# A change to a kernel

A Trainium2 kernel in raw Bass. Each change is traced through the code before it is run; then its result is given, and at the end why.

## The inputs

The reference program's inputs, by name, type and shape:

~~~text
x: float32 [6250, 128]
src: int32 [106250]
dst: int32 [106250]
edge_attr_64: float32 [106250, 64]
L0_gnn_W1: float32 [3, 128, 256]
L0_gnn_b1: float32 [3, 256]
L0_gnn_gamma: float32 [3, 256]
L0_gnn_beta: float32 [3, 256]
L0_gnn_W2: float32 [3, 256, 128]
L0_gnn_b2: float32 [3, 128]
L1_gnn_nw0: float32 [64, 128]
L1_gnn_ew0: float32 [64, 64]
L1_gnn_fnw0: float32 [128, 128]
L1_gnn_fnb0: float32 [128]
L1_gnn_few0: float32 [128, 128]
L1_gnn_feb0: float32 [128]
L1_gnn_g0: float32 [128]
L1_gnn_b0: float32 [128]
L1_gnn_nw1: float32 [64, 128]
L1_gnn_ew1: float32 [64, 128]
L1_gnn_fnw1: float32 [128, 128]
L1_gnn_fnb1: float32 [128]
L1_gnn_few1: float32 [128, 128]
L1_gnn_feb1: float32 [128]
L1_gnn_g1: float32 [128]
L1_gnn_b1: float32 [128]
L1_gnn_nw2: float32 [64, 128]
L1_gnn_ew2: float32 [64, 128]
L1_gnn_fnw2: float32 [128, 128]
L1_gnn_fnb2: float32 [128]
L1_gnn_few2: float32 [128, 128]
L1_gnn_feb2: float32 [128]
L1_gnn_g2: float32 [128]
L1_gnn_b2: float32 [128]
~~~

## The kernel

This version passes the check below. Parts that the changes do not touch are left out, as marked.

~~~python
from contextlib import ExitStack
import concourse.bass as bass
from concourse import mybir
F32, I32, BF16 = mybir.dt.float32, mybir.dt.int32, mybir.dt.bfloat16
ALU = mybir.AluOpType
ACT = mybir.ActivationFunctionType
AX = mybir.AxisListType.X
N, E, D, DE, HID, HALF = 6250, 106250, 128, 64, 256, 64
ROW = D + HALF
L = 3
P = 128
TILE = 125
# ... lines 13 to 15 left out
J = 4
GE = P * J
NG = -(-E // GE)
LAST = E - (NG - 1) * GE
W = P // 3
WW = 2 * W
NP = N + WW
GT = NG // 2
RING = 8
NPAIR, SLOTS = NG // 2, RING // 2
# ... lines 26 to 28 left out
HC = 31 * RING
BEHIND = 3 * RING
DONE = RING + 9
NHC = (NG - BEHIND) // RING
REST = (N - NHC * HC) // 3
# ... lines 34 to 36 left out
        self.base, self.off = base, off
# ... lines 38 to 54 left out
def wait(e, sem, i, m=1, c=None):
    v = i.times(m, m if c is None else c)
    if not isinstance(v, int) or v > 0:
        e.wait_ge(sem, v)
def gnn_kernel(nc, a, out):
    with ExitStack() as ctx:
# ... lines 61 to 74 left out
        acc = sb("acc", [P, 2, NP])
# ... lines 76 to 87 left out
        onehot = sb("onehot", [P, RING, J, P])
# ... lines 89 to 104 left out
        ident = sb("ident", [P, P])
        iota_w = sb("iota_w", [P, WW])
# ... lines 107 to 128 left out
        ps = [ctx.enter_context(nc.psum_tensor(f"ps{i}", [P, 512], F32)) for i in range(8)]
# ... lines 130 to 134 left out
        def by_node(v):
# ... lines 136 to 145 left out
        def by_sixteens(e, to, of, done):
            e.dma_start(to[0:SPLIT], of[0:SPLIT]).then_inc(done, 16)
            e.dma_start(to[SPLIT:TILE], of[SPLIT:TILE]).then_inc(done, 16)
        def begin(e, S):
            e.sem_inc(S("issued"), 1)
# ... lines 151 to 153 left out
        def setup_pool(e, S):
            e.memset(ident[:, :], 1.0).then_inc(S("const"), 1)
# ... lines 156 to 224 left out
        def shift_pe(e, S):
            e.wait_ge(S("max_col"), 1)
            e.transpose(ps[2][0:1, 0:P], small[:, 11:12], ident[:, :]).then_inc(S("max_row"), 1)
# ... lines 228 to 241 left out
        def row_stats(e, S, rows, i, t=None):
# ... lines 243 to 247 left out
        def row_scales(e, S):
# ... lines 249 to 261 left out
            then(e.tensor_scalar(var, var, 1.0 / D, EPS, ALU.mult, ALU.add))
            then(e.tensor_tensor(sc[0:TILE, :], var, diff, ALU.add))
# ... lines 264 to 273 left out
        def normalized(e, rows, i, to):
            for k in range(2):
                t = 2 * i.off + k
                if i.base is None:
                    src, s1, s2 = rows[:, t, :], sc[0:TILE, t:t + 1], sh[0:TILE, t:t + 1]
                else:
                    q = bass.ds(i.times(2, k), 1)
                    src = rows[:, q, :].rearrange("p o d -> p (o d)")
                    s1, s2 = sc[0:TILE, q], sh[0:TILE, q]
                ins = e.activation(to[:, k, :], src, ACT.Relu, bias=s2, scale=s1)
            return ins
        def setup_phase():
            TILES = 2 * NCH
            PART = TILES // 5
# ... lines 288 to 293 left out
            def sync(e, S):
# ... lines 295 to 297 left out
                e.dma_start(start_i, a["starts"].broadcast_to([P, NG])).then_inc(S("indices"), 16)
# ... lines 299 to 315 left out
            def dve(e, S):
                for k in range(5):
                    at = slice(k * PART, (k + 1) * PART)
                    e.wait_ge(S(f"x{k}"), 32)
                    e.tensor_reduce(xmax[0:TILE, at], x_rows[:, at, :], AX, ALU.max).then_inc(S("xmax"), 1)
# ... lines 321 to 327 left out
                e.tensor_tensor(xmax[0:TILE, :], xmax[0:TILE, :], sh[0:TILE, :], ALU.add).then_inc(S("xmax"), 1)
# ... lines 329 to 334 left out
                for i in range(STEPS):
                    n = len(tiles(i)) * TILE
                    e.wait_ge(S("turn"), i + 1)
                    e.tensor_copy(in_order(xT[:, i * STEP * TILE:i * STEP * TILE + n]), by_node(ps[4 + i % 4][:, 0:n])).then_inc(S("xT"), 1)
            def act(e, S):
                for k in range(5):
                    at = slice(k * PART, (k + 1) * PART)
                    by_sixteens(e, x_rows[:, at, :], a["x"][:, k * PART * D:(k + 1) * PART * D].rearrange("p (t d) -> p t d", d=D), S(f"x{k}"))
# ... lines 343 to 351 left out
            def pe(e, S):
                e.wait_ge(S("const"), 6)
                for i in range(STEPS):
                    if i == 4:
                        e.wait_ge(S("worst"), 1)
                        e.transpose(ps[0][0:1, 0:P], small[:, 8:9], ident[:, :]).then_inc(S("worst_row"), 1)
# ... lines 358 to 361 left out
                    for k in range(len(tiles(i))):
                        ins = e.transpose(ps[4 + i % 4][:, k * TILE:(k + 1) * TILE], hrow[i % 4][:, k, :], ident[0:TILE, 0:TILE])
# ... lines 364 to 369 left out
        def node_general(who, e, S):
            if who == "dve":
                def step(i):
                    q = acc[:, 0, cols(i)]
                    e.reciprocal(q, acc[:, 0, cols(i)]).then_inc(S("quot"), 1)
                    wait(e, S("quot"), i, 3, 1)
                    e.tensor_tensor(q, q, acc[:, 1, cols(i)], ALU.mult).then_inc(S("quot"), 1)
                    wait(e, S("quot"), i, 3, 2)
                    e.tensor_tensor(q, q, xT[:, cols(i)], ALU.add).then_inc(S("quot"), 1)
# ... lines 379 to 417 left out
        def all_gather(name, jobs):
            def step(e, S, g):
                for table, dst, idx in jobs:
                    for j in range(J):
                        e.indirect_dma_start(out=dst[:, j, :], out_offset=None, in_=table,
                                             in_offset=bass.IndirectOffsetOnAxis(ap=idx[:, j:j + 1], axis=0)
# ... lines 424 to 434 left out
        def turn_rows(bank, rows, width=P):
            def step(e, S, g):
                for j in range(J):
                    e.transpose(bank[0:width, j * P:(j + 1) * P], rows[:, j, :], ident[:, :])
            return step
        def few0_of(e, bank, t, e0T):
            to = bank[:, :].rearrange("p (h t a q) -> p t h a q", h=2, t=2, a=2)[:, t, :, :, :]
            return e.matmul(to, few0_e[t][:, :], e0T.rearrange("p (h a) q -> p h a q", a=2), start=True, stop=True)
        def edges_general(attr, term):
            m, ex_m, exps = work[:, 0, :], work[:, 1:3, :], work[:, 1, :]
            eaT = work[:, 3, 0:2 * P]
            e0T = work[0:HALF, 5, :]
            er = ring[:, 1, :, 2 * D:2 * D + HALF]
            term_out = spare[:, 0, :]
            def maxima(e, S, g):
                e.tensor_scalar(m, ps[0][:, :], EPS_MSG, None, ALU.add)
                e.drain()
                serial(e, lambda c, d: e.tensor_tensor(greatest[:, d], greatest[:, d], m[:, c], ALU.max))
            def minus(e, S, g):
                e.tensor_scalar(m, ps[0][:, :], EPS_MSG, None, ALU.add)
# ... lines 455 to 458 left out
            def sums(e, S, g):
                e.tensor_tensor(work[:, 2, :], exps, m, ALU.mult)
                e.drain()
                serial(e, lambda c, d: e.tensor_tensor(acc[:, :, d], acc[:, :, d], ex_m[:, :, c], ALU.add))
# ... lines 463 to 468 left out
            def relu_e0(e, S, g):
                e.tensor_scalar(er, ps[4][:, 0:J * HALF].rearrange("p (j c) -> p j c", j=J), 0.0, None, ALU.max)
# ... lines 471 to 482 left out
            def sum_e0(e, S, g):
                e.tensor_copy(e0T, ps[5][0:HALF, :])
                e.drain()
                serial(e, lambda c, d: e.tensor_tensor(Z0[0:HALF, d], Z0[0:HALF, d], e0T[:, c], ALU.add))
# ... lines 487 to 490 left out
            sweeps = [fetch(0) + [("dve", maxima)],
                      fetch(1) + [("dve", minus), ("act", exp), ("dve", sums)]]
            turned = [("sync", load_attr)]
            if attr:
                sweeps.append(turned + [("pe", first_layer), ("dve", relu_e0), ("sync", take_destinations("all_dst2")),
                                        ("pe", turn_rows(ps[5], er, HALF)), ("dve", sum_e0)])
            if term:
                sweeps.append(turned + [("pe", first_layer_T), ("dve", relu_e0T), ("pe", few_e0), ("act", copy_term),
                                        ("sync", store_term)])
            passes = relay(sweeps)
            def part(who, e, S):
                if who == "dve":
                    e.memset(greatest, 0.0)
                    e.memset(acc[:, 0, :], TINY)
                    e.memset(acc[:, 1, :], 0.0)
# ... lines 506 to 509 left out
        def edge_layers_general():
            X, A, T = work[:, 0, :], work[:, 1, :], work[:, 2, :]
# ... lines 512 to 526 left out
            def both_ends(e, S, g):
                e.tensor_tensor(own[:, :, 0:ROW], own[:, :, 0:ROW], other, ALU.add)
            def add_term(e, S, g):
                e.tensor_tensor(X, X, ps[0][:, :], ALU.add)
            def relu_term(e, S, g):
                e.activation(A, X, ACT.Relu, bias=bias(0, 1))
            def copy(bank, dst):
                return lambda e, S, g: e.tensor_copy(dst, bank[:, :])
            def few(bank, name):
                return lambda e, S, g: e.matmul(bank[:, :], lin[name][:, :], X, start=True, stop=True)
            def relu(bank, l):
                return lambda e, S, g: e.activation(A, bank[:, :], ACT.Relu, bias=bias(l, 1))
            def ew(bank, pair):
                def step(e, S, g):
                    for j in range(J):
                        e.matmul(bank[:, j * P:(j + 1) * P], A[:, j * P:(j + 1) * P], pair[:, :], start=True, stop=True)
                return step
            def by_edge(bank, c0):
                return lambda e, S, g: e.activation(own[:, :, c0:c0 + HALF], bank[:, :].rearrange("p (j c) -> p j c", j=J)[:, :, 0:HALF], ACT.Relu)
            def sums(e, S, g):
                e.tensor_copy(T, ps[6][:, :])
                e.drain()
                lo, hi = slice(0, HALF), slice(HALF, P)
                def add(c, d):
                    e.tensor_tensor(Z1[lo, d], Z1[lo, d], T[lo, c], ALU.add)
                    e.tensor_tensor(Z2[hi, d], Z2[hi, d], T[hi, c], ALU.add)
                serial(e, add)
            return relay([[
# ... lines 555 to 560 left out
                ("pe", turn_rows(ps[3], own[:, :, D:2 * D])), ("dve", copy(ps[3], X)), ("pe", few(ps[4], "few1")), ("act", relu(ps[4], 1)),
                ("pe", ew(ps[5], ew2_pair)), ("act", by_edge(ps[5], ROW + HALF)),
                ("pe", turn_rows(ps[6], own[:, :, ROW:ROW + D])), ("dve", sums)]])
        ALL = "baton all_dst0 all_dst1 all_dst2 all_ea all_term all_cols".split()
        def gathers(e, S, i, table, dst, tag):
            s = i.off % RING
            wait(e, S("idx"), i)
            begin(e, S)
            for j in range(J):
                e.indirect_dma_start(out=dst[:, s, j, :], out_offset=None, in_=table,
                                     in_offset=bass.IndirectOffsetOnAxis(ap=idx_ring[:, s, j:j + 1], axis=0)
                                     ).then_inc(S(f"gather{tag}_{s}"), 16)
        def gathered(e, S, i, tag):
            wait(e, S(f"gather{tag}_{i.off % RING}"), i, 8, 64 - 8 * (i.off % RING))
        def first_indices(e, S):
            for g in range(RING):
                e.activation(idx_ring[:, g, :], src_idx[:, g, :], ACT.Copy).then_inc(S("idx"), 1)
        def next_indices(e, S, i):
# ... lines 579 to 588 stand in the diff
        def edges_phase(layer):
            attr, term = layer == 0, layer == 1
            both = attr or term
            late = 3
            eaT = [work[:, b, :] for b in range(4)]
            pair_rows = ring[:, :, :, :].rearrange("p (b k) j c -> p b (k j) c", k=2)
            er = [pair_rows[:, b, :, 2 * D:2 * D + HALF] for b in range(SLOTS)]
            term_out = [spare[:, 2 * b:2 * b + 2, :] for b in range(2)]
            wide = 2 * D + HALF if attr else 2 * D
            flat = onehot[:, :, :, :].rearrange("p s j w -> p (s j w)")
            hot = [flat[:, b * 2 * J * WW:(b + 1) * 2 * J * WW].rearrange("p (t w) -> p t w", w=WW) for b in range(SLOTS)]
            at = SLOTS * 2 * J * WW
# ... lines 601 to 606 stand in the diff
            def chunk(t, at):
                t = t - at
                c = t - BEHIND // 2
                return c if t.off % SLOTS == 0 and (t.base is not None or 0 <= c.off < NHC * SLOTS) else None
            def part(c):
                return slice(c.times(62), c.times(62) + HC) if c.base is None else bass.ds(c.times(62), HC)
            def pair_of(i):
                return bass.ds(i.times(2), 2)
            def summed(e, S, k):
                if k.base is not None or k.off >= 0:
                    wait(e, S("sums"), k)
            def sync(e, S):
                e.dma_start(params[:, :], a["params"][layer, :, :]).then_inc(S("params"), 16)
                if both:
                    def step(i):
# ... lines 622 to 626 left out
                        if term and (i - 3).inside(NPAIR):
                            k = i - 3
                            wait(e, S("term"), k, 2)
# ... lines 630 to 632 left out
                    pipeline(e, NPAIR, SLOTS, SLOTS, 3, step)
                    if term:
# ... lines 635 to 637 left out
            def pool(e, S):
                def step(i):
                    summed(e, S, i - SLOTS)
                    wait(e, S("idx"), i)
                    begin(e, S)
                    for h in range(2):
                        s = 2 * (i.off % SLOTS) + h
# ... lines 645 to 648 left out
                pipeline(e, NPAIR, SLOTS, SLOTS, 0, step)
            def act(e, S):
                e.activation(idx_ring[:, :, :], src_idx[:, 0:RING, :], ACT.Copy).then_inc(S("idx"), SLOTS)
                e.activation(acc[:, 0, 0:N], xT, ACT.Copy).then_inc(S("kept"), 1)
                def landed(i, h):
                    s = 2 * (i.off % SLOTS) + h
                    wait(e, S(f"gather{layer}_{s}"), i, 16, 64 - 16 * (i.off % SLOTS))
                def step(i):
                    if i.inside(NPAIR):
                        b = i.off % SLOTS
# ... lines 659 to 665 left out
                        if i.base is not None or i.off + SLOTS < NPAIR:
                            e.activation(idx_ring[:, 2 * b:2 * b + 2, :], src_idx[:, bass.ds(i.times(2, RING), 2), :],
                                         ACT.Copy).then_inc(S("idx"), 1)
                    if term and (i - 2).inside(NPAIR):
                        k = i - 2
                        for g in range(2):
# ... lines 672 to 674 left out
                            e.activation(term_out[k.off % 2][:, g, :], ps[4 + g][:, :], ACT.Copy).then_inc(S("term"), 1)
                    if (i - 1).inside(NPAIR):
                        k = i - 1
                        wait(e, S("sums"), k)
                        wait(e, S("turned"), k - 2)
                        e.activation(by_node[k.off % 2], ps[k.off % 2][0:WW, 0:wide], ACT.Copy).then_inc(S("by_node"), 1)
                    c = chunk(i, 3)
                    if c is not None:
                        wait(e, S("W1"), c, 1, SLOTS)
                        for h in range(2):
                            ins = e.activation(hid[:, h, part(c)], ps[6][:, h * 256:h * 256 + HC], ACT.Identity, bias=b1[:, h:h + 1])
                        ins.then_inc(S("hid"), SLOTS)
                pipeline(e, NPAIR, SLOTS, 4 * SLOTS, 3, step)
            def pe(e, S):
                def step(i):
# ... lines 690 to 695 left out
                                           ew0_pair[:, :], start=True, stop=True)
                        ins.then_inc(S("e0"), 1)
                    if term and i.inside(NPAIR):
                        b = i.off % 4
                        wait(e, S(f"ea{b}"), i, 4, 16 - 4 * b)
                        wait(e, S("er"), i - 1)
                        e.matmul(ps[7][:, :], ew0_pair[:, :], eaT[b], start=True, stop=True).then_inc(S("e0"), 1)
                    if (i - 1).inside(NPAIR):
                        k = i - 1
                        b = k.off % SLOTS
                        bank = ps[k.off % 2]
                        parts = halves(k)
                        wait(e, S("by_node"), k - 2)
                        wait(e, S("onehot"), k)
                        if attr:
                            wait(e, S("er"), k)
                        for h, (lo, hi) in enumerate(parts):
                            wait(e, S("mexp"), k, 2, h + 1 if len(parts) == 2 else 2)
                            for t in range(lo, hi):
                                ins = e.matmul(bank[0:WW, 0:wide], hot[b][:, t, :], pair_rows[:, b, t, 0:wide],
                                               start=(t == 0), stop=(t == 2 * J - 1))
                        ins.then_inc(S("sums"), 1)
                    if term and (i - 1).inside(NPAIR):
                        k = i - 1
                        wait(e, S("er"), k)
                        for g in range(2):
                            wait(e, S("term"), k - 1, 2, g + 1)
                            for t in range(2):
                                ins = few0_of(e, ps[4 + g], t, er[k.off % SLOTS][:, g * J:(g + 1) * J, :])
                            ins.then_inc(S("few_e0"), 1)
                    if (i - 2).inside(NPAIR):
                        k = i - 2
                        wait(e, S("by_node"), k)
                        wait(e, S("agg0" if attr else "acc"), k - 2)
                        to, rows = ps[2 + k.off % 2], by_node[k.off % 2]
                        e.transpose(to[:, 0:WW], rows[:, D:2 * D], ident[0:WW, 0:WW])
                        ins = e.transpose(to[:, WW:2 * WW], rows[:, 0:D], ident[0:WW, 0:WW])
                        if attr:
                            ins = e.transpose(to[0:HALF, 2 * WW:3 * WW], rows[:, 2 * D:wide], ident[0:WW, 0:WW])
                        ins.then_inc(S("turned"), 1)
                    c = chunk(i, 2)
                    if c is not None:
                        if c.base is None and c.off == 0:
                            e.wait_ge(S("params"), 16)
                        wait(e, S("node"), c, 1, DONE // 2 + 1)
                        wait(e, S("hid"), c, 1, 0)
                        for h in range(2):
                            ins = e.matmul(ps[6][:, h * 256:h * 256 + HC], W1[:, h * P:(h + 1) * P], acc[:, 0, part(c)],
                                           start=True, stop=True)
                        ins.then_inc(S("W1"), SLOTS)
                pipeline(e, NPAIR, SLOTS, 4 * SLOTS, 3, step)
            def dve(e, S):
# ... lines 748 to 758 stand in the diff
                    if attr:
                        summed(e, S, k - SLOTS)
                    else:
                        wait(e, S("few_e0"), k - SLOTS, 2)
                    bank = ps[4 + k.off % 2] if attr else ps[7]
                    e.tensor_scalar(er[k.off % SLOTS], bank[:, :].rearrange("p (j c) -> p j c", c=HALF), 0.0, None,
                                    ALU.max).then_inc(S("er"), 1)
                def step(i):
# ... lines 767 to 770 left out
                    if i.inside(NPAIR):
                        b = i.off % SLOTS
                        parts = halves(i)
                        for h, (lo, hi) in enumerate(parts):
                            wait(e, S("exp"), i, 2, h + 1 if len(parts) == 2 else 2)
                            m = pair_rows[:, b, lo:hi, 0:D]
                            e.scalar_tensor_tensor(out=m, in0=m, scalar=EPS_MSG, in1=pair_rows[:, b, lo:hi, D:2 * D], op0=ALU.add,
                                                   op1=ALU.mult).then_inc(S("mexp"), 2 // len(parts))
                    if (i - late).inside(NPAIR):
                        k = i - late
                        b = k.off % SLOTS
                        by = e.value_load(shifts[0:1, bass.ds(k.times(1), 1)], min_val=0, max_val=WW)
                        wait(e, S("turned"), k)
                        new = ps[2 + k.off % 2][:, 0:2 * WW].rearrange("p (k w) -> p k w", k=2)
                        ins = e.tensor_tensor(sums[b][:, :, 0:WW], sums[b - 1][:, :, bass.ds(by, WW)], new, ALU.add)
                        ins.then_inc(S("acc"), 1)
                        w = e.value_load(starts[0:1, bass.ds(k.times(2), 1)], min_val=0, max_val=N - 1)
                        if attr:
                            wait(e, S("agg0"), k - 1)
                            place = Z0[0:HALF, bass.ds(w, WW)]
                            e.tensor_tensor(place, place, ps[2 + k.off % 2][0:HALF, 2 * WW:3 * WW], ALU.add).then_inc(S("agg0"), 1)
                        wait(e, S("acc"), k)
                        e.reciprocal(aggr[b], sums[b][:, 0, 0:WW]).then_inc(S("over"), 1)
                    if term and i.inside(NPAIR):
                        first_layer(i)
                    if i.base is not None or i.off + 1 < NPAIR:
                        onehot_of(i - -1)
                        if attr:
                            first_layer(i - -1)
                    if (i - late).inside(NPAIR):
                        wait(e, S("over"), k)
                        e.tensor_tensor(aggr[b], aggr[b], sums[b][:, 1, 0:WW], ALU.mult).then_inc(S("quot"), 1)
                        if k.base is None and k.off == 0:
                            e.wait_ge(S("kept"), 1)
                    c = chunk(i, 4)
                    if c is not None:
                        wait(e, S("hid"), c, 1, SLOTS)
# ... lines 808 to 810 left out
                        ins.then_inc(S("stats"), SLOTS)
                    if (i - late).inside(NPAIR):
                        wait(e, S("quot"), k)
                        wait(e, S("node"), k - 1)
                        e.tensor_tensor(acc[:, 0, bass.ds(w, WW)], aggr[b], xT_all[:, bass.ds(w, WW)],
                                        ALU.add).then_inc(S("node"), 1)
                pipeline(e, NPAIR, SLOTS, 4 * SLOTS, late, step)
                e.wait_ge(S("stats"), NHC * SLOTS)
            names = ["params", "kept", "over", "quot", "node", "issued", "er", "exp", "e0", "agg0", "mexp", "acc", "sums", "zero",
                     "onehot", "idx", "W1", "hid", "stats", "by_node", "turned"] + ["few_e0", "term"] + [f"{n}{s}" for n in ("ea", "term_out") for s in range(4)]
            def general_sync(e, S):
                e.dma_start(params[:, :], a["params"][layer, :, :]).then_inc(S("params"), 16)
                edges_general(attr, term)("sync", e, S)
                e.wait_ge(S("params"), 16)
            general = general_part(edges_general(attr, term))
            general["sync"] = general_sync
            return (("edges", names, dict(sync=sync, pool=pool, act=act, pe=pe, dve=dve)),
                    ("general edges", ["issued", "params", "quot"] + ALL, general))
        def nodes_phase(last, whole):
            left = [(NHC * HC + n * REST, REST) for n in range(3)]
            left = [(c * HC, HC) for c in range(NHC)] + left if whole else left
# ... lines 832 to 843 left out
            def dve(e, S):
                for n, (at, width) in enumerate(left):
                    e.wait_ge(S("hid"), n + 1)
                    for h in range(2):
                        c = (first + n) * RING
                        e.bn_stats(stat[:, h, c:c + 6], hid[:, h, at:at + width]).then_inc(S("stats"), 1)
                e.wait_ge(S("stats"), 2 * len(left))
# ... lines 851 to 859 left out
                then(e.tensor_scalar(sc[:, 0:2], var, EPS, None, ALU.add))
# ... lines 861 to 867 left out
                def out_rows(i):
                    if i.inside(NCH):
# ... lines 870 to 875 left out
                        e.tensor_scalar(b, ps[i.off % 4][:, 0:CH], b2[:, :], 0.0, ALU.add, ALU.max).then_inc(S("x_new"), 1)
                    if not last and (i - 2).inside(NCH):
# ... lines 878 to 880 left out
                        e.tensor_copy(hrow[k.off % 4], ps[4 + k.off % 4][0:TILE, 0:2 * D].rearrange("p (k d) -> p k d", k=2)
                                      ).then_inc(S("rows"), 1)
                    if last and (i - 2).inside(NCH):
                        k = i - 2
                        at = slice(2 * k.off, 2 * k.off + 2) if k.base is None else bass.ds(k.times(2), 2)
                        wait(e, S("turn"), k)
                        e.tensor_tensor(mid_rows[:, at, :], mid_rows[:, at, :],
                                        ps[4 + k.off % 4][0:TILE, 0:2 * D].rearrange("p (k d) -> p k d", k=2), ALU.add).then_inc(S("rows"), 1)
                    if last and (i - 3).inside(NCH):
                        k = i - 3
                        wait(e, S("rows"), k)
# ... lines 892 to 904 left out
            def act(e, S):
                for n, (at, width) in enumerate(left):
                    e.wait_ge(S("W1"), n + 1)
                    for h in range(2):
                        ins = e.activation(hid[:, h, at:at + width], ps[n % 5][:, h * 256:h * 256 + width], ACT.Identity,
# ... lines 910 to 922 left out
            def pe(e, S):
                for n, (at, width) in enumerate(left):
                    if n >= 5:
                        e.wait_ge(S("hid"), n - 4)
                    for h in range(2):
                        ins = e.matmul(ps[n % 5][:, h * 256:h * 256 + width], W1[:, h * P:(h + 1) * P], acc[:, 0, at:at + width],
                                       start=True, stop=True)
                    ins.then_inc(S("W1"), 1)
                def out_rows(i):
# ... lines 932 to 938 left out
                    if (i - 1).inside(NCH):
                        k = i - 1
                        wait(e, S("x_new"), k)
                        wait(e, S("rows"), k - 4)
                        for t in range(2):
                            ins = e.transpose(ps[4 + k.off % 4][0:TILE, t * D:(t + 1) * D],
                                              xc[k.off % 4][:, t:CH:2], ident[:, :])
# ... lines 946 to 949 left out
            def sync(e, S):
                if last:
                    by_sixteens(e, mid_rows, a["x"].rearrange("p (t d) -> p t d", d=D), S("x_in"))
                    def keep(i):
                        wait(e, S("rows"), i)
# ... lines 955 to 961 left out
                def step(i):
                    wait(e, S("rows"), i)
# ... lines 964 to 967 left out
            names = "W1 hid issued mid_out x_in row_stats x_new x_kept stats scale var root norm W2 turn cmax hr rows".split() + TABLE + SHIFT
# ... lines 969 to 973 left out
        def hidden_phase():
# ... lines 975 to 980 left out
            zero = spare[0:W, 2, 0:3 * ROW // 2].bitcast(BF16)
            def pe(e, S):
                def step(i):
                    if (i - 1).inside(NCH):
# ... lines 985 to 987 left out
                        for t in range(2):
                            ins = e.transpose(ps[k.off % 2][:, t * TILE:(t + 1) * TILE], nrow[k.off % 4][:, t, :],
                                              ident[0:TILE, 0:TILE])
# ... lines 991 to 1001 left out
                    if (i - 5).inside(NCH):
# ... lines 1003 to 1007 left out
                        for t in range(2):
                            nodes = slice(k.times(CH, t), k.times(CH, CH), 2)
                            to = ps[6 + k.off % 2][0:TILE, t * ROW:(t + 1) * ROW]
                            e.matmul(to[:, 0:D], Z0[:, nodes], few0_h[:, :], start=True, stop=True)
                            ins = e.matmul(to[:, D:ROW], x1[k.off % 4][:, t:CH:2], nw1_pair[:, 0:HALF],
                                           start=True, stop=True)
                        ins.then_inc(S("by_node"), 1)
                for i in range(NCH + 5):
                    step(At(None, i))
            def act(e, S):
                row_roots(e, S)
                def step(i):
# ... lines 1020 to 1022 left out
                    if (i - 2).inside(NCH):
                        k = i - 2
                        wait(e, S("nw0"), k)
                        e.activation(Z0[HALF:P, cols(k)], ps[2 + k.off % 2][HALF:P, 0:CH], ACT.Relu).then_inc(S("h0"), 1)
                    if (i - 3).inside(NCH):
                        k = i - 3
                        wait(e, S("fnw0"), k)
                        wait(e, S("by_node"), k - 4)
                        e.activation(x1[k.off % 4], ps[4][:, 0:CH], ACT.Relu, bias=bias(0, 0)).then_inc(S("y"), 1)
                    if (i - 5).inside(NCH):
                        k = i - 5
                        wait(e, S("nw1"), k)
                        e.activation(Z1[HALF:P, cols(k)], ps[5][HALF:P, 0:CH], ACT.Relu).then_inc(S("h1"), 1)
                pipeline(e, NCH, 4, 8, 5, step)
            def dve(e, S):
                e.memset(zero, 0.0).then_inc(S("zero"), 1)
# ... lines 1039 to 1041 left out
                def step(i):
                    if (i - 1).inside(NCH):
# ... lines 1044 to 1046 left out
                        e.tensor_copy(in_order(xc[k.off % 2]), by_node(ps[k.off % 2][:, 0:CH])).then_inc(S("xc"), 1)
                    if (i - 4).inside(NCH):
                        k = i - 4
                        wait(e, S("y"), k)
                        e.tensor_scalar(x1[k.off % 4], x1[k.off % 4], bias(0, 2), bias(0, 3), ALU.mult, ALU.add).then_inc(S("x1"), 1)
                    if (i - 6).inside(NCH):
                        k = i - 6
                        b = k.off % 4
                        wait(e, S("by_node"), k)
                        wait(e, S(TABLE[b]), k, 8, -8 * b)
                        new = ps[6 + k.off % 2][0:TILE, 0:2 * ROW].rearrange("p (k d) -> p k d", k=2)
                        e.tensor_copy(hrow[b][:, :, 0:D], new[:, :, 0:D]).then_inc(S("few_rows"), 1)
                        e.tensor_scalar(hrow[b][:, :, D:ROW], new[:, :, D:ROW], 0.0, None, ALU.max).then_inc(S("h1_rows"), 1)
# ... lines 1060 to 1062 left out
                        e.tensor_copy(parts[b][:, :, 0, :], hrow[b]).then_inc(S("high"), 1)
                        wait(e, S("high"), k, 2, 1)
                        wait(e, S("low"), k - 2)
                        e.tensor_tensor(rest[b % 2], hrow[b], parts[b][:, :, 0, :], ALU.subtract).then_inc(S("high"), 1)
                pipeline(e, NCH, 4, 12, 6, step)
            def pool(e, S):
                def step(i):
                    b = i.off % 4
                    begin(e, S)
                    e.memset(Z1[0:HALF, cols(i)], 0.0).then_inc(S("z"), 1)
                    e.memset(Z2[:, cols(i)], 0.0).then_inc(S("z"), 1)
                    wait(e, S("high"), i, 2)
                    wait(e, S(f"hp{b}"), i, 8, -8 * b)
                    begin(e, S)
                    e.tensor_copy(parts[b][:, :, 1, :], rest[b % 2]).then_inc(S("mid"), 1)
                    wait(e, S("mid"), i)
                    begin(e, S)
                    e.tensor_tensor(parts[b][:, :, 2, :], rest[b % 2], parts[b][:, :, 1, :], ALU.subtract).then_inc(S("low"), 1)
                for i in range(NCH):
                    step(At(None, i))
                e.memset(Z1[0:HALF, N:NP], 0.0).then_inc(S("z"), 1)
                e.memset(Z2[:, N:NP], 0.0).then_inc(S("z"), 1)
                e.wait_ge(S("z"), 2 * NCH + 2)
            def sync(e, S):
                e.wait_ge(S("zero"), 1)
                e.dma_start(h_parts[N:N + W, :, :].rearrange("r k d -> r (k d)"), zero).then_inc(S("zeros"), 16)
                def step(i):
# ... lines 1090 to 1093 left out
                    if (i - 1).inside(NCH):
                        k = i - 1
                        b = k.off % 4
                        wait(e, S("low"), k)
# ... lines 1098 to 1102 left out
                stores(e, S, ["hp0", "hp1", "hp2", "hp3"], NCH)
                e.wait_ge(S("zeros"), 16)
            names = "issued by_group var root scale norm n n_turn xc nw0 fnw0 nw1 by_node h0 y h1 x1 few_rows h1_rows high mid low zero zeros z hp0 hp1 hp2 hp3".split() + TABLE
            return ("hidden", names, dict(sync=sync, pool=pool, act=act, pe=pe, dve=dve))
        def edge_layers_phase():
            X1 = [xT_all[:, s * GE:(s + 1) * GE] for s in range(RING)]
            A, X2, C = ([work[:, 2 * n + b, :] for b in range(2)] for n in range(3))
            rows = ring[:, :, :, 0:ROW]
            left = xT_all[:, RING * GE:(RING + 1) * GE].rearrange("p (j c) -> p j c", j=J)
# ... lines 1112 to 1117 stand in the diff
                    if i.inside(NG):
                        s = i.off % RING
                        wait(e, S("turn2"), i - RING)
                        begin(e, S)
                        wait(e, S("one_hotT"), i - 4)
                        begin(e, S)
                        at = bass.ds(i.times(1), 1)
                        src = rel_rows[at, :, :].rearrange("o j p -> o (j p)").broadcast_to([3 * W, GE])
                        e.dma_start(relb[:, i.off % 4, :], src).then_inc(S(f"rel{i.off % 4}"), 16)
                        w = e.value_load(starts[0:1, at], min_val=0, max_val=N - 1)
                        for q in range(3):
                            e.dma_start(window[q * W:(q + 1) * W, s, :], h_parts[bass.ds(w, W), q, :]).then_inc(S(f"window{s}"), 16)
                        e.dma_start(X1[s], e0_few[at, :, :].rearrange("o p q -> (o p) q")).then_inc(S(f"term{s}"), 16)
                pipeline(e, NG, RING, RING, 0, step)
            def pool(e, S):
                def step(i):
                    wait(e, S("turn2"), i - RING)
                    gathers(e, S, i, h_table, rows, TAG)
                pipeline(e, NG, RING, RING, 0, step)
            def turn(e, S, i, bank, c0, out_rows, w0):
                s = i.off % RING
                for j in range(J):
                    e.matmul(bank[:, j * P:(j + 1) * P], ring[:, s, j, c0:c0 + P], ident[:, :], is_transpose=True,
                             start=(j == 0), stop=False, skip_group_check=True)
                return e.matmul(bank[0:out_rows, :], window[:, s, w0:w0 + out_rows], onehotT[:, s % 4, :], start=False, stop=True,
                                skip_group_check=True)
            def pe(e, S):
                def step(i):
                    if i.inside(NG):
# ... lines 1147 to 1149 left out
                        wait(e, S("one_hotT"), i)
                        wait(e, S("X1"), i - 1)
                        turn(e, S, i, ps[0], 0, P, 0).then_inc(S("turn1"), 1)
                    if (i - 1).inside(NG):
                        k = i - 1
                        wait(e, S("A"), k)
                        wait(e, S("e1"), k - 2)
                        for j in range(J):
                            ins = e.matmul(ps[1 + k.off % 2][:, j * P:(j + 1) * P], A[k.off % 2][:, j * P:(j + 1) * P], ew1_pair[:, :],
                                           start=True, stop=True)
                        ins.then_inc(S("ew1"), 1)
                    if (i - 2).inside(NG):
                        k = i - 2
                        wait(e, S("e1"), k)
                        wait(e, S("X2"), k - 2)
                        turn(e, S, k, ps[3 + k.off % 2], D, HALF, D).then_inc(S("turn2"), 1)
                    if (i - 3).inside(NG):
                        k = i - 3
                        wait(e, S("X2"), k)
                        wait(e, S("C"), k - 1)
                        e.matmul(ps[5][:, :], lin["few1"][:, :], X2[k.off % 2], start=True, stop=True).then_inc(S("few1"), 1)
                    if (i - 4).inside(NG):
                        k = i - 4
                        wait(e, S("C"), k)
                        wait(e, S("e2"), k - 1)
                        for j in range(J):
                            ins = e.matmul(ps[6][:, j * P:(j + 1) * P], C[k.off % 2][:, j * P:(j + 1) * P], ew2_pair[:, :],
                                           start=True, stop=True)
                        ins.then_inc(S("ew2"), 1)
                    if (i - 7).inside(NG):
                        k = i - 7
                        s = k.off % RING
                        wait(e, S("low"), k)
                        wait(e, S("agg"), k - 1, 2)
                        wait(e, S("onehot"), k)
                        for j in range(J):
                            for q in range(3):
                                ins = e.matmul(ps[7][:, 0:W], parts[k.off % 2][q][:, j, :], onehot_b[:, s, j, 0:W],
                                               start=(j == q == 0), stop=(j == J - 1 and q == 2))
                        ins.then_inc(S("sums"), 1)
                pipeline(e, NG, RING, 2 * RING, 7, step)
            def act(e, S):
                first_indices(e, S)
                def by_edge(k, bank, c0, name):
                    return e.activation(ring[:, k.off % RING, :, c0:c0 + HALF],
                                        bank[:, :].rearrange("p (j c) -> p j c", j=J)[:, :, 0:HALF], ACT.Relu).then_inc(S(name), 1)
                def step(i):
                    if i.inside(NG):
                        gathered(e, S, i, TAG)
                        next_indices(e, S, i)
                        wait(e, S("X1"), i)
                        wait(e, S("ew1"), i - 2)
                        e.activation(A[i.off % 2], X1[i.off % RING], ACT.Relu, bias=bias(0, 1)).then_inc(S("A"), 1)
# ... lines 1203 to 1205 left out
                    if (i - 6).inside(NG):
                        k = i - 6
                        wait(e, S("left"), k)
                        e.activation(parts[k.off % 2][1], left, ACT.Copy).then_inc(S("mid"), 1)
                    if (i - 5).inside(NG):
                        k = i - 5
                        wait(e, S("e2"), k)
                        wait(e, S("sums"), k - 2)
                        e.activation(parts[k.off % 2][0], ring[:, k.off % RING, :, ROW:ROW + D], ACT.Copy).then_inc(S("high"), 1)
                    if (i - 3).inside(NG):
                        k = i - 3
                        wait(e, S("few1"), k)
                        wait(e, S("ew2"), k - 2)
                        e.activation(C[k.off % 2], ps[5][:, :], ACT.Relu, bias=bias(1, 1)).then_inc(S("C"), 1)
                    if (i - 4).inside(NG):
                        wait(e, S("ew2"), i - 4)
# ... lines 1222 to 1227 stand in the diff
                    e.tensor_scalar(onehotT[:, i.off % 4, :], relb[:, i.off % 4, :], iota_p[0:3 * W, :], None,
                                    ALU.is_equal).then_inc(S("one_hotT"), 1)
                def step(i):
                    if i.base is None and i.off == 0:
                        hots(i)
                    if (i - -1).inside(NG):
                        hots(i - -1)
                    if i.inside(NG):
                        s = i.off % RING
                        wait(e, S("turn1"), i)
                        wait(e, S(f"term{s}"), i, 2, 16 - 2 * s)
                        e.tensor_tensor(X1[s], X1[s], ps[0][:, :], ALU.add).then_inc(S("X1"), 1)
                    if (i - 2).inside(NG):
                        k = i - 2
                        wait(e, S("turn2"), k)
                        wait(e, S("few1"), k - 2)
                        e.tensor_copy(X2[k.off % 2], ps[3 + k.off % 2][:, :]).then_inc(S("X2"), 1)
                    if (i - 8).inside(NG):
                        k = i - 8
                        w = window_start(e, k)
                        wait(e, S("sums"), k)
                        wait(e, S("agg"), k - 1, 2)
                        for half, Z in ((slice(0, HALF), Z1), (slice(HALF, P), Z2)):
                            place = Z[half, bass.ds(w, W)]
                            e.tensor_tensor(place, place, ps[7][half, 0:W], ALU.add).then_inc(S("agg"), 1)
# ... lines 1253 to 1259 stand in the diff
                        e.tensor_tensor(parts[k.off % 2][2], left, parts[k.off % 2][1], ALU.subtract).then_inc(S("low"), 1)
                    if (i - 5).inside(NG):
                        k = i - 5
                        wait(e, S("high"), k)
                        wait(e, S("low"), k - 1)
# ... lines 1265 to 1271 stand in the diff
                    ("general edge layers", ["issued"] + ALL, general_part(edge_layers_general())))
        def output_phase():
            y = [work[:, b, 0:CH] for b in range(2)]
            z = [work[:, b, 256:256 + CH] for b in range(2)]
            xm = rowring(2)
            orow = rowring(4)
            MID = ["mid0", "mid1", "mid2", "mid3"]
            def pe(e, S):
                def step(i):
# ... lines 1281 to 1283 left out
                    if (i - 1).inside(NCH):
# ... lines 1285 to 1287 left out
                        e.matmul(ps[2 + k.off % 2][0:HALF, 0:CH], lin["nw2"][:, 0:HALF], y[k.off % 2], start=True, stop=True).then_inc(S("nw2"), 1)
# ... lines 1289 to 1293 left out
                    if (i - 3).inside(NCH):
# ... lines 1295 to 1297 left out
                        for t in range(2):
                            ins = e.transpose(ps[6 + k.off % 2][0:TILE, t * D:(t + 1) * D], z[k.off % 2][:, t:CH:2],
                                              ident[:, :])
                        ins.then_inc(S("turn"), 1)
                pipeline(e, NCH, 4, 8, 3, step)
            def act(e, S):
                def step(i):
# ... lines 1305 to 1308 left out
                    if (i - 1).inside(NCH):
                        k = i - 1
                        wait(e, S("nw2"), k)
                        e.activation(Z2[0:HALF, cols(k)], ps[2 + k.off % 2][0:HALF, 0:CH], ACT.Relu).then_inc(S("h2"), 1)
# ... lines 1313 to 1318 left out
            def dve(e, S):
                def step(i):
                    if i.inside(NCH):
                        wait(e, S("y"), i)
                        e.tensor_scalar(y[i.off % 2], y[i.off % 2], bias(1, 2), bias(1, 3), ALU.mult, ALU.add).then_inc(S("x2"), 1)
                    if (i - 2).inside(NCH):
                        k = i - 2
                        wait(e, S("z"), k)
                        e.tensor_scalar(z[k.off % 2], z[k.off % 2], bias(2, 2), bias(2, 3), ALU.mult, ALU.add).then_inc(S("x3"), 1)
                    if (i - 3).inside(NCH):
# ... lines 1329 to 1333 left out
                        e.tensor_tensor(orow[b], xm[b], ps[6 + k.off % 2][0:TILE, 0:2 * D].rearrange("p (k d) -> p k d", k=2),
                                        ALU.add).then_inc(S("out"), 1)
# ... lines 1336 to 1350 left out
            names = "issued fnw1 nw2 fnw2 turn y h2 z x2 x3 out".split() + TABLE + MID
# ... lines 1352 to 1360 left out
            def S(name):
                if name.startswith("gather"):
                    if name not in gather_sems:
                        gather_sems[name] = sem(name)
                    return gather_sems[name]
                return shared[turn][used.index(name)]
# ... lines 1367 to 1409 left out
def laid_out(x, np):
# ... lines 1411 to 1417 left out
    def turned(name, swap=False):
        w = x["L1_gnn_" + name].T
        w = np.concatenate([w, w]) if len(w) == HALF else w
        return np.concatenate([w[HALF:], w[:HALF]]) if swap else w
    mats = {n: np.zeros((P, P), np.float32) for n in MATS}
    for n in ("few1", "fnw0", "fnw1", "fnw2"):
        mats[n][:, :] = turned(n, n == "fnw2")
    mats["nw2"][:, 0:HALF] = turned("nw2")
    for n in ("nw0", "nw1", "ew1", "ew2"):
        mats[n][:, 0:HALF] = mats[n][:, HALF:] = turned(n)
    mats["ew0"][0:HALF, 0:HALF] = mats["ew0"][HALF:, HALF:] = turned("ew0")[0:HALF]
    few0 = turned("few0", True)
    mats["few0_e0"][0:HALF] = mats["few0_e1"][HALF:] = few0[0:HALF]
    mats["few0_h"][HALF:] = few0[HALF:]
# ... lines 1432 to 1457 left out
~~~

## The check

Each version is built for the chip and then run in the instruction-level simulator with its race detector on. The run must end, and the outputs must be finite and agree with the reference within bounds. A version can fail by a data race, a semaphore race, a deadlock, NaN or inf, wrong values, a read of memory that it has not written, or a refusal by the build. The simulator fills memory that was never written with NaN and refuses most reads of bytes that still belong to an earlier tile.

## Change 1, to the kernel above

~~~diff
--- before.py
+++ after.py
@@ -579,10 +579,10 @@
             if i.base is not None or i.off + RING < NG:
                 e.activation(idx_ring[:, i.off % RING, :].rearrange("p (o j) -> p o j", o=1),
                              src_idx[:, bass.ds(i.times(1, RING), 1), :], ACT.Copy).then_inc(S("idx"), 1)
-        def make_onehot(e, i, onehot):
+        def make_onehot(e, i, onehot, columns):
             g = bass.ds(i.times(1), 1)
             to = rel[:, g, :].rearrange("p o j -> p (o j)").rearrange("p (j o) -> p j o", o=1).broadcast_to([P, J, W])
-            at = iota_w[:, 0:W].rearrange("p (o w) -> p o w", o=1).broadcast_to([P, J, W])
+            at = columns.rearrange("p (o w) -> p o w", o=1).broadcast_to([P, J, W])
             return e.tensor_tensor(onehot[:, i.off % RING, :, 0:W], to, at, ALU.is_equal)
         def window_start(e, i):
             return e.value_load(starts[0:1, bass.ds(i.times(1), 1)], min_val=0, max_val=N - 1)
@@ -601,6 +601,7 @@
             sums = [flat[:, at + b * 4 * WW:at + (b + 1) * 4 * WW].rearrange("p (k w) -> p k w", k=2) for b in range(SLOTS)]
             by_node = [work[0:WW, 4 + b, 0:wide] for b in range(2)]
             aggr = [work[:, 4 + b // 2, 336 + b % 2 * WW:336 + (b % 2 + 1) * WW] for b in range(SLOTS)]
+            columns = ps[2][:, 400:400 + WW]
             LASTPAIR = NPAIR - 1
             def halves(i):
                 return [(0, J), (J, 2 * J)] if i.base is None and i.off == LASTPAIR else [(0, 2 * J)]
@@ -748,11 +749,12 @@
                 for t in sums:
                     e.memset(t[:, 0, :], TINY).then_inc(S("zero"), 1)
                     e.memset(t[:, 1, :], 0.0).then_inc(S("zero"), 1)
-                e.wait_ge(S("zero"), 2 * SLOTS)
+                e.tensor_copy(columns, iota_w[:, :]).then_inc(S("zero"), 1)
+                e.wait_ge(S("zero"), 2 * SLOTS + 1)
                 def onehot_of(i):
                     summed(e, S, i - SLOTS)
                     to = rel[:, pair_of(i), :].rearrange("p g j -> p (g j)").rearrange("p (j o) -> p j o", o=1).broadcast_to([P, 2 * J, WW])
-                    at = iota_w[:, :].rearrange("p (o w) -> p o w", o=1).broadcast_to([P, 2 * J, WW])
+                    at = columns.rearrange("p (o w) -> p o w", o=1).broadcast_to([P, 2 * J, WW])
                     e.tensor_tensor(hot[i.off % SLOTS], to, at, ALU.is_equal).then_inc(S("onehot"), 1)
                 def first_layer(k):
                     wait(e, S("e0"), k)
@@ -1112,6 +1114,7 @@
             parts = [[xT_all[:, (RING + 1) * GE + (3 * b + q) * GE // 2:(RING + 1) * GE + (3 * b + q + 1) * GE // 2]
                       .bitcast(BF16).rearrange("p (j c) -> p j c", j=J) for q in range(3)] for b in range(2)]
             onehot_b = onehot[:, :, :, :].rearrange("p s j w -> p (s j w)").bitcast(BF16).rearrange("p (s j w) -> p s j w", s=RING, j=J)
+            columns = ps[7][:, 256:256 + W]
             TAG = "h"
             def sync(e, S):
                 def step(i):
@@ -1222,6 +1225,8 @@
                         by_edge(i - 4, ps[6], ROW + HALF, "e2")
                 pipeline(e, NG, RING, RING, 6, step)
             def dve(e, S):
+                e.tensor_copy(columns, iota_w[:, 0:W]).then_inc(S("columns"), 1)
+                e.wait_ge(S("columns"), 1)
                 def hots(i):
                     wait(e, S(f"rel{i.off % 4}"), i, 4, 16 - 4 * (i.off % 4))
                     wait(e, S("turn2"), i - 4)
@@ -1253,7 +1258,7 @@
                     if (i - 4).inside(NG):
                         k = i - 4
                         wait(e, S("sums"), k - RING)
-                        make_onehot(e, k, onehot_b).then_inc(S("onehot"), 1)
+                        make_onehot(e, k, onehot_b, columns).then_inc(S("onehot"), 1)
                     if (i - 6).inside(NG):
                         k = i - 6
                         wait(e, S("mid"), k)
@@ -1265,7 +1270,7 @@
                         e.tensor_tensor(left, ring[:, k.off % RING, :, ROW:ROW + D], parts[k.off % 2][0],
                                         ALU.subtract).then_inc(S("left"), 1)
                 pipeline(e, NG, RING, 2 * RING, 8, step)
-            names = ["issued", "idx", "high", "left", "mid", "low", "sums", "one_hotT", "onehot", "X1", "X2", "turn1", "turn2", "few1", "A", "C",
+            names = ["issued", "columns", "idx", "high", "left", "mid", "low", "sums", "one_hotT", "onehot", "X1", "X2", "turn1", "turn2", "few1", "A", "C",
                      "ew1", "ew2", "e1", "e2", "agg"] + [f"{n}{s}" for n in ("window", "term") for s in range(RING)] + \
                     [f"rel{s}" for s in range(4)]
             return (("edge layers", names, dict(sync=sync, pool=pool, act=act, pe=pe, dve=dve)),
~~~

### Trace

1. Diff, hunk by hunk.
 - `make_onehot` gains a parameter `columns`, which replaces `iota_w[:, 0:W]` as the second input of `is_equal`.
 - `edges_phase` defines `columns = ps[2][:, 400:400 + WW]`.
 - Its `dve` copies `iota_w` there, incrementing "zero", and the wait goes from `2 * SLOTS` to `2 * SLOTS + 1`. `onehot_of` now reads `columns`.
 - `edge_layers_phase` defines `columns = ps[7][:, 256:256 + W]`.
 - Its `dve` copies `iota_w[:, 0:W]` there and waits on the new semaphore "columns" for 1.
 - The call of `make_onehot` passes `columns`.
 - `names` gains "columns".

2. Shapes. W = 128 // 3 = 42 and WW = 84. The first view covers fp32 columns 400 to 483 of 512. The second covers 256 to 297. Both stay within one 2 KiB bank, and `iota_w` is `[P, WW]`, so each copy matches in shape. The only printed caller of `make_onehot` passes the new argument.

3. Legality. VectorE may read and write PSUM, and the write is fp32. The Trainium skill (PSUM page) says that a VectorE instruction given two PSUM tensor inputs reads the second as zeros. Here `to` comes from `rel`, which every printed use slices like an SBUF table, although its allocation is left out. The output `hot` is a view of `onehot`, made with `sb`. One PSUM input remains, so this is allowed.

4. Is the count on "zero" right? The loop over `sums` has SLOTS = 4 views with two memsets each, giving 8. The copy gives a ninth, and the wait is for 9. All nine are on VectorE and "zero" has no other printed incrementer in this phase. The first `onehot_of` therefore sees written columns.

5. Is the count on "columns" right? There is one increment and a wait for 1. The name is in `names`, so `used.index(name)` can find it. The list held 21 + 16 + 4 = 41 names and now holds 42, a modest growth. How many semaphores are taken in all is in lines left out.

6. Do other writers overwrite the constants? In `edges_phase` the PE writes `to[:, 0:WW]`, `to[:, WW:2 * WW]` and, with attr, `to[0:HALF, 2 * WW:3 * WW]`, hence columns 0 to 251. Columns 400 to 483 keep their bytes. In `edge_layers_phase` the PE writes `ps[7][:, 0:W]`, columns 0 to 41. A `start` matmul clears written bits over the bank but not data, so the values survive. The bytes are disjoint.

7. Is byte disjointness enough? A PSUM bank may not be touched by two engines at once in the same quadrant, even at disjoint columns. The PSUM page states that TensorE-write with VectorE-read at other columns of the same bank × quadrant raises the collision. All partitions are read here, so every quadrant is involved. The question is whether each read of `columns` is ordered with each PE write into that bank.

8. `edges_phase`, first trips. PE at i = 2 handles k = 0: `wait(e, S("by_node"), k)` needs by_node ≥ 1, and the wait on acc or agg0 for k - 2 = -2 is -1, which emits nothing. It then transposes into `ps[2 + 0]` and increments "turned". DVE at i = 2 runs mexp for pair 2, then `onehot_of(i - -1)`, which is pair 3 and reads ps[2]. Its only printed wait is `summed(e, S, 3 - 4)`, which is empty. DVE waits for "turned" of pair 0 only at i = 3, where late = 3 gives k = 0. Lines 767 to 770 stand before this block and are unseen.

9. Does another path order them? mexp of pair 2 waits on "exp" for pair 2. ACT issues that in its step 2, after `by_node` for pair 0 in its step 1. That puts `onehot_of(3)` after ACT's copy of pair 0 has at least been issued. The PE transpose of pair 0 also follows that copy. Both are successors of one event, and neither waits for the other.
 In the other direction, PE transpose 0 requires "by_node" 1, and sums of pair 1 requires "onehot" 2. Neither requires "onehot" 4. So the transpose into ps[2] and the read of ps[2] may overlap.

10. Middle trip, i = 10. PE transposes pair 8 into ps[2] after by_node ≥ 9 and acc (or agg0) ≥ 7. DVE handles pair 7 in ps[3], then `onehot_of(11)` after sums ≥ 8, reading ps[2]. "turned" ≥ 9 is awaited only in DVE's step 11. This is the same opening on every even pair. Before the change, of ps[2] and ps[3] DVE touched only `ps[2 + 7 % 2]` = ps[3] in that step, and two banks alternated precisely with "turned" and "acc" (or agg0). The last even pairs behave alike until `onehot_of` ends at pair NPAIR - 1.

11. `edge_layers_phase`. NG = ceil(106250 / 512) = 208. DVE at i = 8 does the adds of k = 0 from ps[7], raising "agg" to 2, then `make_onehot` for k = 4, which reads ps[7]. PE at i = 8 handles k = 1: it waits low ≥ 2, agg ≥ 2 and onehot ≥ 2, then starts twelve matmuls into ps[7].
 The increment of "agg" that DVE gives just before the one-hot is the one that can release them, and onehot ≥ 2 was met at i = 5. "low" for k = 1 comes from DVE at i = 7, so it is already met. The PE write and the one-hot read are unordered, almost certainly overlapping. Middle trip i = 100: PE sums for 93 wait agg of 92, and DVE adds 92, then reads ps[7] for one-hot 96. The same holds.

12. The initial copies themselves: in `edges_phase` the first transpose follows sums of pair 0, which follows onehot 1, which follows the copy. In `edge_layers_phase` the first sums waits onehot 1, also after the copy. Those writes are ordered within their phase.

13. Weighing. Counts, bytes and operands hold. What remains is bank sharing between PE writes and DVE reads that nothing orders: ps[2] in the edges phases from pair 0 onward, and ps[7] in the edge layers. The ps[2] case is met first. Values would stay right in a byte-exact model, so the expected first failure is the race detector reporting a PSUM bank conflict.

Verdict before the run: it fails with a data race (chance of passing: 8 in 100).

### Result

The version failed with a data race.

~~~text
PsumBankConflict: PSUM bank conflict (core 0): PE WRITE(ps2) and the earlier DVE READ(ps2) both use PSUM bank 2, partitions 0-31, and nothing orders them: the earlier instruction is DVE instruction #142 and engine PE is only synchronized with DVE instructions through #141.
Prior Instruction I-16071 : DVE TensorTensor out=[dt.float32@onehot_set+1344:[[4096, 128], [1, 672]]] in=[dt.float32@rel_set+16:[[832, 128], [1, 8], [0, 84]], dt.float32@ps2_set+400:[[512, 128], [0, 8], [1, 84]]] op=AluOpType.is_equal  update:S[phase1_sem14]++1
Current Instruction I-9849 :  PE Matmult wait:S[phase1_sem19]>=1 out=[dt.float32@ps2_set:[[512, 128], [1, 84]]] in=[dt.float32@ident_set:[[128, 84], [1, 84]], dt.float32@work_set+2176:[[3072, 84], [1, 128]]] start_tensor_calc=True stop_tensor_calc=True is_transpose=True tile_size=(128, 128) tile_position=(0, 0) 
~~~

## Trying a fix

Steps 7 to 11 found it. The PE Matmult writing `ps2` is the transpose of pair 0; `rel_set+16` makes DVE #142 pair 2's one-hot, a step before step 8's. The repair keeps PSUM columns, reading each bank between PE's write and its release, with guards for first writes; ps[7] too.

~~~diff
--- before.py
+++ after.py
@@ -602,5 +602,5 @@
             by_node = [work[0:WW, 4 + b, 0:wide] for b in range(2)]
             aggr = [work[:, 4 + b // 2, 336 + b % 2 * WW:336 + (b % 2 + 1) * WW] for b in range(SLOTS)]
-            columns = ps[2][:, 400:400 + WW]
+            columns = [ps[2 + b][:, 400:400 + WW] for b in range(2)]
             LASTPAIR = NPAIR - 1
             def halves(i):
@@ -729,4 +729,6 @@
                         wait(e, S("by_node"), k)
                         wait(e, S("agg0" if attr else "acc"), k - 2)
+                        if k.base is None and k.off < 2:
+                            e.wait_ge(S("onehot"), k.off + 3)
                         to, rows = ps[2 + k.off % 2], by_node[k.off % 2]
                         e.transpose(to[:, 0:WW], rows[:, D:2 * D], ident[0:WW, 0:WW])
@@ -750,10 +752,11 @@
                     e.memset(t[:, 0, :], TINY).then_inc(S("zero"), 1)
                     e.memset(t[:, 1, :], 0.0).then_inc(S("zero"), 1)
-                e.tensor_copy(columns, iota_w[:, :]).then_inc(S("zero"), 1)
-                e.wait_ge(S("zero"), 2 * SLOTS + 1)
+                for t in columns:
+                    e.tensor_copy(t, iota_w[:, :]).then_inc(S("zero"), 1)
+                e.wait_ge(S("zero"), 2 * SLOTS + 2)
                 def onehot_of(i):
                     summed(e, S, i - SLOTS)
                     to = rel[:, pair_of(i), :].rearrange("p g j -> p (g j)").rearrange("p (j o) -> p j o", o=1).broadcast_to([P, 2 * J, WW])
-                    at = columns.rearrange("p (o w) -> p o w", o=1).broadcast_to([P, 2 * J, WW])
+                    at = columns[i.off % 2].rearrange("p (o w) -> p o w", o=1).broadcast_to([P, 2 * J, WW])
                     e.tensor_tensor(hot[i.off % SLOTS], to, at, ALU.is_equal).then_inc(S("onehot"), 1)
                 def first_layer(k):
@@ -779,4 +782,8 @@
                             e.scalar_tensor_tensor(out=m, in0=m, scalar=EPS_MSG, in1=pair_rows[:, b, lo:hi, D:2 * D], op0=ALU.add,
                                                    op1=ALU.mult).then_inc(S("mexp"), 2 // len(parts))
+                    if (i - late).inside(NPAIR):
+                        wait(e, S("turned"), i - late)
+                    if i.base is not None or i.off + 1 < NPAIR:
+                        onehot_of(i - -1)
                     if (i - late).inside(NPAIR):
                         k = i - late
@@ -797,5 +804,4 @@
                         first_layer(i)
                     if i.base is not None or i.off + 1 < NPAIR:
-                        onehot_of(i - -1)
                         if attr:
                             first_layer(i - -1)
@@ -1186,4 +1192,6 @@
                         wait(e, S("agg"), k - 1, 2)
                         wait(e, S("onehot"), k)
+                        if k.base is None and k.off == 0:
+                            e.wait_ge(S("onehot"), 4)
                         for j in range(J):
                             for q in range(3):
@@ -1249,4 +1257,10 @@
                         e.tensor_copy(X2[k.off % 2], ps[3 + k.off % 2][:, :]).then_inc(S("X2"), 1)
                     if (i - 8).inside(NG):
+                        wait(e, S("sums"), i - 8)
+                    if (i - 4).inside(NG):
+                        k = i - 4
+                        wait(e, S("sums"), k - RING)
+                        make_onehot(e, k, onehot_b, columns).then_inc(S("onehot"), 1)
+                    if (i - 8).inside(NG):
                         k = i - 8
                         w = window_start(e, k)
@@ -1256,8 +1270,4 @@
                             place = Z[half, bass.ds(w, W)]
                             e.tensor_tensor(place, place, ps[7][half, 0:W], ALU.add).then_inc(S("agg"), 1)
-                    if (i - 4).inside(NG):
-                        k = i - 4
-                        wait(e, S("sums"), k - RING)
-                        make_onehot(e, k, onehot_b, columns).then_inc(S("onehot"), 1)
                     if (i - 6).inside(NG):
                         k = i - 6
~~~

Pair n's one-hot reads ps[2 + n % 2] after "turned" of pair n - 4 and before "acc" or "agg0" frees that bank. PE's first two turns wait for onehot 3 and 4. In ps[7] the one-hot stands between "sums" and "agg", and the first sums wait for 4. No cycle of waits appears. The risks are the left-out lines, the unseen loop prologue, and how the simulator treats columns whose written bits a matmul cleared. Chance of passing: 80 in 100.

The patched version passed the check.

The run confirms the orders set at the three banks together; no bank's part was tested alone, and the patched version was not run on a chip. The patch cures the fault and keeps the PSUM columns. PE's next write to a shared bank now also waits for the one-hot. The guards for first writes likely rest on unrolled first trips.

## Why change 1 failed

The Trainium skill's PSUM page decides the case: two engines on one bank × quadrant at the same time collide even at disjoint columns. The change put one-hot reads into a bank that PE writes, with no wait between them. A chip can raise the error and return wrong data. The kernel before the change read `iota_w` from SBUF, and its printed DVE reads of ps[2] in `edges_phase` were ordered by "turned" and by "acc" or "agg0".

The trace in hindsight. The forecast was right, by the true cause. Step 7 decided it, with steps 8 and 9 showing that neither side waits for the other. Step 8 began one trip late, with `onehot_of(3)`; the gap is the same for the read in the message. The result settles the ps[2] doubt. The ps[7] fault of step 11 never showed in a run of its own: the patched version orders that bank too, so its pass does not prove that part alone. The pass agrees with step 6 that the constants survive in the bank. Steps 3, 5 and 8 noted left-out lines, on `rel`, the semaphore total and the start of the DVE step; the message shows `rel_set` as the first input, and the runs raise nothing on the others.

To carry over. When a constant is moved into spare columns of a PSUM bank, check its first write and each read of it against every other engine's access to that bank and quadrant, not against the bytes alone. Existing waits may cover only the old accesses.
